# A change to a kernel

A Trainium2 kernel in Tile for eight cores. Each change is traced through the code before it is run; then its result is given, and at the end why.

## The inputs

From the reference program:

~~~python
kernel_name = 'mk_xattn_ffn_d1_seqx_r8_d9a661'
~~~

The reference program's inputs, by name, type and shape, before any split over the cores:

~~~text
x: bfloat16 [2, 512, 128]
ctx_1024: bfloat16 [2, 32, 128]
L0_xattn_Wq: bfloat16 [128, 128]
L0_xattn_Wk: bfloat16 [128, 128]
L0_xattn_Wv: bfloat16 [128, 128]
L0_xattn_Wo: bfloat16 [128, 128]
L0_xattn_bo: bfloat16 [128]
L0_ffn_centroids: bfloat16 [8, 128]
L0_ffn_gamma: bfloat16 [8, 128]
L0_ffn_beta: bfloat16 [8, 128]
L0_ffn_W1: bfloat16 [8, 512, 128]
L0_ffn_b1: bfloat16 [8, 512]
L0_ffn_W2: bfloat16 [8, 128, 512]
L0_ffn_b2: bfloat16 [8, 128]
~~~

## The kernel

This version passes the check below.

~~~python
import numpy as np
import ml_dtypes
from concourse import mybir
import concourse.bass as bass
BF = mybir.dt.bfloat16
F32 = mybir.dt.float32
U32 = mybir.dt.uint32
AF = mybir.ActivationFunctionType
ALU = mybir.AluOpType
AX = mybir.AxisListType
EPS = 1e-5
SCALE = float(np.float32(1.0) / np.sqrt(np.float32(8.0)))
NEG = -1e30
def input_shard_spec():
    return {
        "x": ("core_a", ("core_b", "hbm"), None),
        "ctx_1024": ("core_a", None, None),
    }
def _consts():
    p = np.arange(128)
    km8 = ((p[:, None] // 8) % 8 == np.arange(8)[None, :]).astype(np.float32)
    bm = (p[:, None] // 32 == np.arange(32)[None, :] // 8).astype(np.float32)
    iota = np.broadcast_to(np.arange(8)[None, :], (128, 8)).astype(np.float32)
    return np.concatenate([km8, bm, iota], axis=1).astype(ml_dtypes.bfloat16)
def kernel(tc, ins, outs):
    nc = tc.nc
    with tc.tile_pool(name="sb", bufs=1) as sb, \
         tc.tile_pool(name="wk", bufs=3) as wk, \
         tc.tile_pool(name="ps", bufs=1, space=bass.MemoryType.PSUM) as ps:
        with tc.manual_schedule():
            _body(tc, nc, ins, outs[0], sb, wk, ps)
def _body(tc, nc, ins, out, sb, wk, ps):
    a128 = _consts()
    d128 = nc.inline_tensor(a128, name="cst128")
    def T(shape, dt=BF, name=None):
        return sb.tile(shape, dt, name=name)
    def tp(shape, dt=BF, name=None):
        return ps.tile(shape, dt, name=name, tag="t", bufs=2)
    def hp(shape, dt=F32, name=None):
        return ps.tile(shape, dt, name=name, tag="h", bufs=3)
    V, A, P, PE = nc.vector, nc.scalar, nc.gpsimd, nc.tensor
    wq_n = T([128, 128], name="wq_n")
    nc.sync.dma_start(out=wq_n[:], in_=ins["L0_xattn_Wq"][:])
    xs = T([128, 128], name="xs")
    nc.sync.dma_start(out=xs[:], in_=ins["x"][0])
    pidt = T([32, 1], U32, name="pidt")
    nc.sync.dma_start(out=pidt[:], in_=nc.partition_id_tensor[:].broadcast_to([32, 1]))
    wk_n = T([128, 128], name="wk_n")
    A.dma_start(out=wk_n[:], in_=ins["L0_xattn_Wk"][:])
    ctx = T([32, 128], name="ctx")
    A.dma_start(out=ctx[:], in_=ins["ctx_1024"][0])
    wv_n = T([128, 128], name="wv_n")
    A.dma_start(out=wv_n[:], in_=ins["L0_xattn_Wv"][:])
    A.preload_act_table_set("natural_log_exp_and_others")
    ones = T([128, 128], name="ones")
    V.memset(ones[:], 1.0)
    ident = T([128, 128], name="ident")
    P.affine_select(out=ident[:], in_=ones[:], pattern=[[-1, 128]], base=0, channel_multiplier=1,
                    compare_op=ALU.is_equal, fill=0.0)
    c128 = T([128, a128.shape[1]], name="c128")
    P.dma_start(out=c128[:], in_=d128[:])
    sm = T([25, 128], name="sm")
    P.dma_start(out=sm[0:8], in_=ins["L0_ffn_centroids"][:])
    wo_n = T([128, 128], name="wo_n")
    P.dma_start(out=wo_n[:], in_=ins["L0_xattn_Wo"][:])
    R = T([32, 256], name="R")
    P.affine_select(out=R[:].rearrange("p (h k) -> p h k", k=32),
                    in_=ones[0:32, 0:32].unsqueeze(1).broadcast_to([32, 8, 32]),
                    pattern=[[0, 8], [-1, 32]], base=0, channel_multiplier=1,
                    compare_op=ALU.is_equal, fill=0.0)
    zer = T([32, 128], name="zer")
    V.memset(zer[:], 0.0)
    M0 = T([32, 128], name="M0")
    P.affine_select(out=M0[:], in_=zer[:], pattern=[[1, 128]], base=0, channel_multiplier=-1,
                    compare_op=ALU.is_ge, fill=NEG)
    P.dma_start(out=sm[24:25], in_=ins["L0_xattn_bo"][:].unsqueeze(0))
    P.dma_start(out=sm[8:16], in_=ins["L0_ffn_gamma"][:])
    P.dma_start(out=sm[16:24], in_=ins["L0_ffn_beta"][:])
    b1 = T([8, 512], name="b1")
    P.dma_start(out=b1[:], in_=ins["L0_ffn_b1"][:])
    b2 = T([1, 1024], name="b2")
    P.dma_start(out=b2[:], in_=ins["L0_ffn_b2"][:].rearrange("e d -> (e d)").unsqueeze(0))
    sel = T([128, 8, 128], name="sel")
    P.affine_select(out=sel[:], in_=ones[:].unsqueeze(1).broadcast_to([128, 8, 128]),
                    pattern=[[-1, 8], [0, 128]], base=0, channel_multiplier=1,
                    compare_op=ALU.is_equal, fill=0.0)
    w1T = T([128, 4096], name="w1T")
    for i in range(2):
        nc.sync.dma_start_transpose(
            out=w1T[:, i * 2048:(i + 1) * 2048].unsqueeze(1),
            in_=ins["L0_ffn_W1"][4 * i:4 * i + 4].rearrange("e f d -> (e f) d"))
    w2T = T([128, 4, 1024], name="w2T")
    nc.sync.dma_start_transpose(out=w2T[:], in_=ins["L0_ffn_W2"][:].rearrange("e d f -> (e d) f"))
    km8 = c128[:, 0:8]
    bm = c128[:, 8:40]
    cst = T([128, 4], F32, name="cst")
    V.memset(cst[:, 0:1], EPS)
    V.memset(cst[:, 1:2], float(np.log(SCALE)))
    V.memset(cst[:, 2:3], EPS * EPS)
    vx = T([128, 4, 32], name="vx")
    bM = T([128, 64], name="bM")
    V.memset(bM[:], 0.0)
    b1p = T([128, 512], name="b1p")
    V.memset(b1p[:], 0.0)
    dum = ps.tile([128, 128], F32, name="dum", tag="y", bufs=2)
    def warm(n):
        for _ in range(n):
            PE.matmul(dum[:], lhsT=ones[:], rhs=ones[:], start=True, stop=True)
    warm(18)
    pk = tp([128, 160], name="pk")
    PE.transpose(pk[:, 0:128], wk_n[:], ident[:])
    PE.transpose(pk[:, 128:160], ctx[:], ident[0:32, 0:32])
    wkT = T([128, 128], name="wkT")
    A.copy(wkT[:], pk[:, 0:128])
    ctxT = T([128, 4, 32], name="ctxT")
    A.copy(ctxT[:], pk[:, 128:160].unsqueeze(1).broadcast_to([128, 4, 32]))
    wsum = T([128, 1], F32, name="wsum")
    V.reduce_sum(wsum[:], wq_n[:], axis=AX.X)
    wqc = T([128, 128], name="wqc")
    V.scalar_tensor_tensor(wqc[:], wsum[:].broadcast_to([128, 128]), -1.0 / 128, wq_n[:], op0=ALU.mult, op1=ALU.add)
    st = T([128, 6], F32, name="st")
    mv = T([128, 2], F32, name="mv")
    V.bn_stats(st[:], xs[:])
    px = tp([128, 128], name="px")
    PE.transpose(px[:], xs[:], ident[:])
    xT = T([128, 128], name="xT")
    V.tensor_copy(xT[:], px[:])
    pq = hp([128, 128], BF, name="pq")
    PE.transpose(pq[:], wqc[:], ident[:])
    wqT = T([128, 128], name="wqT")
    A.copy(wqT[:], pq[:])
    pkt = hp([128, 32], name="pkt")
    PE.matmul(pkt[:], lhsT=wkT[:], rhs=ctxT[:, 0, :], start=True, stop=True)
    kbd = T([128, 8, 32], name="kbd")
    V.tensor_tensor(
        kbd[:], pkt[:].unsqueeze(1).broadcast_to([128, 8, 32]),
        km8.unsqueeze(2).broadcast_to([128, 8, 32]), op=ALU.mult)
    kbdf = kbd[:].rearrange("p h k -> p (h k)")
    pqt = hp([128, 128], F32, name="pqt")
    PE.matmul(pqt[:], lhsT=wqT[:], rhs=xT[:], start=True, stop=True)
    qT = T([128, 128], name="qT")
    A.copy(qT[:], pqt[:])
    V.bn_aggr(mv[:], st[:])
    lv = T([128, 1], F32, name="lv")
    A.activation(lv[:], mv[:, 1:2], AF.Ln, bias=cst[:, 0:1])
    rs = T([128, 1], F32, name="rs")
    A.activation(rs[:], lv[:], AF.Exp, scale=-0.5, bias=cst[:, 1:2])
    pa = T([32, 1], U32, name="pa")
    V.tensor_scalar(pa[:], pidt[:], 3, None, op0=ALU.bitwise_and)
    fl = T([32, 1], F32, name="fl")
    V.tensor_scalar(fl[:], pa[:], 0.0, None, op0=ALU.is_equal)
    msk = T([32, 128], name="msk")
    V.tensor_scalar(msk[:], M0[:], fl[:], None, op0=ALU.mult)
    sc = [hp([128, 256], name=f"sc{j}") for j in range(2)]
    for j in range(2):
        PE.matmul(sc[j][:], lhsT=msk[:], rhs=R[:], start=True, stop=False)
    for j in range(2):
        PE.matmul(sc[j][:], lhsT=qT[64 * j:64 * j + 64, :], rhs=kbdf[64 * j:64 * j + 64, :], start=False, stop=True)
    pv = tp([128, 128], name="pv")
    PE.transpose(pv[:], wv_n[:], ident[:])
    wvT = T([128, 128], name="wvT")
    V.tensor_copy(wvT[:], pv[:])
    psm = tp([128, 25], BF, name="psm")
    PE.transpose(psm[:, 0:8], sm[0:8], ident[0:8, 0:8])
    IC = T([128, 136], name="IC")
    P.tensor_copy(IC[:, 0:128], ident[:])
    A.copy(IC[:, 128:136], psm[:, 0:8])
    nm = T([128, 16], F32, name="nm")
    sd = T([128, 16, 32], F32, name="sd")
    pr = T([128, 16, 32], name="pr")
    for j in range(2):
        V.tensor_reduce(nm[:, 8 * j:8 * j + 8], sc[j][:].rearrange("p (h k) -> p h k", k=32), axis=AX.X, op=ALU.max)
    for j in range(2):
        V.tensor_tensor(sd[:, 8 * j:8 * j + 8, :], sc[j][:].rearrange("p (h k) -> p h k", k=32),
                        nm[:, 8 * j:8 * j + 8].unsqueeze(2).broadcast_to([128, 8, 32]), op=ALU.subtract)
    for j in range(2):
        A.activation(pr[:, 8 * j:8 * j + 8, :], sd[:, 8 * j:8 * j + 8, :], AF.Exp, scale=rs[:])
    pvr = tp([128, 4, 32], F32, name="pvr")
    PE.matmul(pvr[:], lhsT=ctxT[:].rearrange("p a b -> p (a b)"), rhs=wvT[:], start=True, stop=True)
    V.tensor_tensor(vx[:], pvr[:], bm.unsqueeze(1).broadcast_to([128, 4, 32]), op=ALU.mult)
    WW = T([128, 136], name="WW")
    pwo = tp([128, 128], BF, name="pwo")
    PE.transpose(pwo[:], wo_n[:], ident[:])
    warm(8)
    prf = pr[:].rearrange("p h k -> p (h k)")
    pT = T([128, 4, 128], name="pT")
    den = T([128, 16], F32, name="den")
    pps = []
    for j in range(2):
        pp = hp([128, 2, 128], BF, name=f"pp{j}")
        for g in range(2):
            PE.transpose(pp[:, g, :], prf[:, (2 * j + g) * 128:(2 * j + g + 1) * 128], ident[:])
        pps.append(pp)
        V.reduce_sum(den[:, 8 * j:8 * j + 8], pr[:, 8 * j:8 * j + 8, :], axis=AX.X)
    A.copy(pT[:, 0:2, :], pps[0][:])
    V.tensor_copy(pT[:, 2:4, :], pps[1][:])
    rec = T([128, 16], F32, name="rec")
    V.reciprocal(rec[:], den[:])
    A.copy(WW[:, 0:128], pwo[:])
    py = tp([128, 4, 32], F32, name="py")
    for g in range(4):
        PE.matmul(py[:, g, :], lhsT=pT[:, g, :], rhs=vx[:, g, :], start=True, stop=True)
    pw8 = tp([128, 16], F32, name="pw8")
    PE.matmul(pw8[:, 0:8], lhsT=wo_n[:], rhs=IC[:, 128:136], start=True, stop=True)
    PE.matmul(pw8[:, 8:16], lhsT=ones[:], rhs=IC[:, 128:136], start=True, stop=True)
    A.copy(WW[:, 128:136], pw8[:, 0:8])
    csum = T([128, 8], F32, name="csum")
    A.copy(csum[:], pw8[:, 8:16])
    yn = T([128, 128], name="yn")
    V.tensor_tensor(
        yn[:].rearrange("p (h e) -> p h e", e=8),
        py[:].rearrange("p g (h e) -> p (g h) e", e=8),
        rec[:].unsqueeze(2).broadcast_to([128, 16, 8]), op=ALU.mult)
    psm2 = hp([128, 25], BF, name="psm2")
    PE.transpose(psm2[:], sm[:], ident[0:25, 0:25])
    boB = T([128, 128], name="boB")
    A.copy(boB[:], psm2[:, 24:25].broadcast_to([128, 128]))
    x2 = ps.tile([128, 136], F32, name="x2", tag="x2")
    PE.matmul(x2[:], lhsT=xT[:], rhs=IC[:], start=True, stop=False)
    pyt = tp([128, 128], name="pyt")
    PE.transpose(pyt[:], yn[:], ident[:])
    yT = T([128, 128], name="yT")
    V.tensor_copy(yT[:], pyt[:])
    gT = T([128, 8], F32, name="gT")
    V.tensor_copy(gT[:], psm2[:, 8:16])
    V.tensor_copy(bM[:, 0:64:9], psm2[:, 16:24])
    PE.matmul(x2[:], lhsT=boB[:], rhs=IC[:], start=False, stop=False)
    PE.matmul(x2[:], lhsT=yT[:], rhs=WW[:], start=False, stop=True)
    pb = hp([8, 512], F32, name="pb")
    PE.matmul(pb[:], lhsT=ident[0:8, 0:8], rhs=b1[:], start=True, stop=False)
    for e in range(8):
        PE.matmul(pb[:], lhsT=bM[:, e * 8:e * 8 + 8], rhs=w1T[:, e * 512:(e + 1) * 512],
                  start=False, stop=(e == 7))
    w1g = T([128, 4096], name="w1g")
    def scale_w1(e, eng):
        sl = slice(e * 512, (e + 1) * 512)
        if eng is A:
            A.activation(w1g[:, sl], w1T[:, sl], AF.Copy, scale=gT[:, e:e + 1])
        else:
            eng.tensor_scalar_mul(w1g[:, sl], w1T[:, sl], gT[:, e:e + 1])
    scale_w1(0, A)
    scale_w1(4, P)
    scale_w1(5, P)
    scale_w1(6, P)
    scale_w1(7, P)
    st2 = T([128, 6], F32, name="st2")
    mv2 = T([128, 2], F32, name="mv2")
    V.bn_stats(st2[:], x2[:, 0:128])
    V.bn_aggr(mv2[:], st2[:])
    lv2 = T([128, 2], F32, name="lv2")
    r2 = T([128, 2], F32, name="r2")
    A.activation(lv2[:, 1:2], mv2[:, 1:2], AF.Ln, scale=1.0 + EPS, bias=cst[:, 2:3])
    A.activation(r2[:, 1:2], lv2[:, 1:2], AF.Exp, scale=-0.5)
    A.copy(b1p[0:8, :], pb[:])
    A.activation(lv2[:, 0:1], mv2[:, 1:2], AF.Ln, bias=cst[:, 0:1])
    A.activation(r2[:, 0:1], lv2[:, 0:1], AF.Exp, scale=-0.5)
    scale_w1(1, V)
    z = T([128, 128], name="z")
    V.tensor_scalar(z[:], x2[:, 0:128], mv2[:, 0:1], r2[:, 1:2], op0=ALU.subtract, op1=ALU.mult)
    ys = []
    def yinit(j):
        y = ps.tile([128, 4, 128], F32, name=f"y{j}", tag="y", bufs=2)
        PE.matmul(y[:], lhsT=ones[0:1, :], rhs=b2[:, j * 512:(j + 1) * 512], start=True, stop=False,
                  skip_group_check=True)
        ys.append(y)
    hs = {}
    def bias(e):
        h = hp([128, 4, 128], name=f"h{e}") if e % 5 < 3 else tp([128, 4, 128], F32, name=f"h{e}")
        hs[e] = h
        for c in range(4):
            PE.matmul(h[:, c, :], lhsT=b1p[:, c * 128:(c + 1) * 128], rhs=sel[:, e, :],
                      start=(c == 0), stop=False, skip_group_check=True)
    yinit(0)
    yinit(1)
    bias(0)
    bias(1)
    pz = tp([128, 128], name="pz")
    PE.transpose(pz[:], z[:], ident[:])
    bias(2)
    zT = T([128, 128], name="zT")
    V.tensor_copy(zT[:], pz[:])
    scale_w1(2, V)
    scale_w1(3, V)
    nmu = T([128, 1], F32, name="nmu")
    V.tensor_scalar_mul(nmu[:], mv2[:, 0:1], -1.0)
    S = T([128, 8], F32, name="S")
    V.scalar_tensor_tensor(S[:], csum[:], nmu[:], x2[:, 128:136], op0=ALU.mult, op1=ALU.add)
    mx = T([128, 8], F32, name="mx")
    V.max(mx[:], S[:])
    ix = T([128, 8], U32, name="ix")
    V.max_index(ix[:], mx[:], S[:])
    us = T([128, 1], F32, name="us")
    V.tensor_scalar(us[:], mx[:, 0:1], r2[:, 0:1], -80.0, op0=ALU.mult, op1=ALU.max)
    ue = T([128, 1], F32, name="ue")
    A.activation(ue[:], us[:], AF.Exp, scale=-1.0)
    ixf = T([128, 1], F32, name="ixf")
    V.tensor_copy(ixf[:], ix[:, 0:1])
    r1p = T([128, 1], F32, name="r1p")
    V.tensor_scalar_add(r1p[:], r2[:, 0:1], 1.0)
    mb = T([128, 1], F32, name="mb")
    V.tensor_tensor(mb[:], nmu[:], r2[:, 0:1], op=ALU.mult)
    V.tensor_scalar_add(ue[:], ue[:], 1.0)
    al = T([128, 1], F32, name="al")
    V.reciprocal(al[:], ue[:])
    iota = T([128, 8], F32, name="iota")
    P.tensor_copy(iota[:], c128[:, 40:48])
    gate = T([128, 8], F32, name="gate")
    V.tensor_scalar(gate[:], iota[:], ixf[:], al[:], op0=ALU.is_equal, op1=ALU.mult)
    acc = T([128, 128], F32, name="acc")
    V.tensor_scalar(acc[:], x2[:, 0:128], r1p[:], mb[:], op0=ALU.mult, op1=ALU.add)
    res = T([128, 128], name="res")
    def up(e):
        h = hs[e]
        for c in range(4):
            o = e * 512 + c * 128
            PE.matmul(h[:, c, :], lhsT=w1g[:, o:o + 128], rhs=zT[:], start=False, stop=(c == 3),
                      skip_group_check=True)
        a = wk.tile([128, 4, 128], BF, name=f"a{e}", tag="a", bufs=3)
        if e in (2, 5):
            V.tensor_scalar_max(a[:], h[:], 0.0)
        else:
            A.activation(a[:], h[:], AF.Relu)
        return a
    def down(e, a):
        y = ys[e // 4]
        for c in range(4):
            PE.matmul(y[:, e % 4, :], lhsT=a[:, c, :], rhs=w2T[:, c, e * 128:(e + 1) * 128],
                      start=False, stop=(c == 3), skip_group_check=True)
        dst = res if e == 7 else acc
        V.scalar_tensor_tensor(dst[:], y[:, e % 4, :], gate[:, e:e + 1], acc[:],
                               op0=ALU.mult, op1=ALU.add)
    aa = {}
    aa[0] = up(0)
    aa[1] = up(1)
    bias(3)
    bias(4)
    for e in range(8):
        if e + 2 < 8:
            aa[e + 2] = up(e + 2)
        down(e, aa[e])
        if e + 5 < 8:
            bias(e + 5)
    every = T([128, 8, 128], name="every")
    with tc.collective(replica_groups=[list(range(8))], shared_outs=[every[:]], sems=1) as cc:
        (recv,) = cc.sems
        cc.remote_dma_broadcast_einops(every[:], res[:], remote_sem=recv, repeat="R p f -> S p R f")
        cc.wait_inc(recv, 16, acquire=[every[:]])
    nc.sync.dma_start(out=out.rearrange("b (r p) f -> p (b r) f", p=128), in_=every[:])
~~~

## The check

Each version is built for the chip and then run in the instruction-level simulator with its race detector on. The run must end, and the outputs must be finite and agree with the reference within bounds. A version can fail by a data race, a semaphore race, a deadlock, NaN or inf, wrong values, a read of memory that it has not written, or a refusal by the build. The simulator fills memory that was never written with NaN and refuses most reads of bytes that still belong to an earlier tile. Tile gives a tile its slot at its first write; tiles of one tag take their slots in the order in which the code first writes them, while other ready work may be reordered; a deadlock over slots is found when the kernel is built.

## Change 1, to the kernel above

~~~diff
--- before.py
+++ after.py
@@ -16,12 +16,6 @@
         "x": ("core_a", ("core_b", "hbm"), None),
         "ctx_1024": ("core_a", None, None),
     }
-def _consts():
-    p = np.arange(128)
-    km8 = ((p[:, None] // 8) % 8 == np.arange(8)[None, :]).astype(np.float32)
-    bm = (p[:, None] // 32 == np.arange(32)[None, :] // 8).astype(np.float32)
-    iota = np.broadcast_to(np.arange(8)[None, :], (128, 8)).astype(np.float32)
-    return np.concatenate([km8, bm, iota], axis=1).astype(ml_dtypes.bfloat16)
 def kernel(tc, ins, outs):
     nc = tc.nc
     with tc.tile_pool(name="sb", bufs=1) as sb, \
@@ -30,8 +24,6 @@
         with tc.manual_schedule():
             _body(tc, nc, ins, outs[0], sb, wk, ps)
 def _body(tc, nc, ins, out, sb, wk, ps):
-    a128 = _consts()
-    d128 = nc.inline_tensor(a128, name="cst128")
     def T(shape, dt=BF, name=None):
         return sb.tile(shape, dt, name=name)
     def tp(shape, dt=BF, name=None):
@@ -39,132 +31,160 @@
     def hp(shape, dt=F32, name=None):
         return ps.tile(shape, dt, name=name, tag="h", bufs=3)
     V, A, P, PE = nc.vector, nc.scalar, nc.gpsimd, nc.tensor
+    ones = T([128, 128], name="ones")
+    V.memset(ones[:], 1.0)
+    ctx = T([128, 128], name="ctx")
+    V.memset(ctx[:], 0.0)
+    smc = T([128, 128], name="smc")
+    V.memset(smc[:], 0.0)
+    smg = T([128, 128], name="smg")
+    V.memset(smg[:], 0.0)
+    zer = T([128, 128], name="zer")
+    V.memset(zer[:], 0.0)
+    b2p = T([128, 128], name="b2p")
+    V.memset(b2p[:], 0.0)
+    b1p = T([128, 512], name="b1p")
+    V.memset(b1p[:], 0.0)
+    cst = T([128, 3], F32, name="cst")
+    V.memset(cst[:, 0:1], EPS)
+    V.memset(cst[:, 1:2], float(np.log(SCALE)))
+    V.memset(cst[:, 2:3], EPS * EPS)
+    iota = T([128, 8], F32, name="iota")
+    for e in range(8):
+        V.memset(iota[:, e:e + 1], float(e))
     wq_n = T([128, 128], name="wq_n")
     nc.sync.dma_start(out=wq_n[:], in_=ins["L0_xattn_Wq"][:])
+    wk_n = T([128, 128], name="wk_n")
+    A.dma_start(out=wk_n[:], in_=ins["L0_xattn_Wk"][:])
+    A.preload_act_table_set("natural_log_exp_and_others")
     xs = T([128, 128], name="xs")
     nc.sync.dma_start(out=xs[:], in_=ins["x"][0])
-    pidt = T([32, 1], U32, name="pidt")
-    nc.sync.dma_start(out=pidt[:], in_=nc.partition_id_tensor[:].broadcast_to([32, 1]))
-    wk_n = T([128, 128], name="wk_n")
-    A.dma_start(out=wk_n[:], in_=ins["L0_xattn_Wk"][:])
-    ctx = T([32, 128], name="ctx")
-    A.dma_start(out=ctx[:], in_=ins["ctx_1024"][0])
+    pidt = T([128, 1], U32, name="pidt")
+    nc.sync.dma_start(out=pidt[:], in_=nc.partition_id_tensor[:].broadcast_to([128, 1]))
     wv_n = T([128, 128], name="wv_n")
-    A.dma_start(out=wv_n[:], in_=ins["L0_xattn_Wv"][:])
-    A.preload_act_table_set("natural_log_exp_and_others")
-    ones = T([128, 128], name="ones")
-    V.memset(ones[:], 1.0)
+    nc.sync.dma_start(out=wv_n[:], in_=ins["L0_xattn_Wv"][:])
+    nc.sync.dma_start(out=smc[0:8], in_=ins["L0_ffn_centroids"][:])
+    w1T = []
+    for i in range(4):
+        w = T([128, 1024], name=f"w1T{i}")
+        nc.sync.dma_start_transpose(
+            out=w[:].unsqueeze(1), in_=ins["L0_ffn_W1"][2 * i:2 * i + 2].rearrange("e f d -> (e f) d"))
+        w1T.append(w)
+    w2T = []
+    for i in range(2):
+        w = T([128, 4, 512], name=f"w2T{i}")
+        nc.sync.dma_start_transpose(
+            out=w[:], in_=ins["L0_ffn_W2"][4 * i:4 * i + 4].rearrange("e d f -> (e d) f"))
+        w2T.append(w)
+    P.dma_start(out=ctx[0:32], in_=ins["ctx_1024"][0])
     ident = T([128, 128], name="ident")
     P.affine_select(out=ident[:], in_=ones[:], pattern=[[-1, 128]], base=0, channel_multiplier=1,
                     compare_op=ALU.is_equal, fill=0.0)
-    c128 = T([128, a128.shape[1]], name="c128")
-    P.dma_start(out=c128[:], in_=d128[:])
-    sm = T([25, 128], name="sm")
-    P.dma_start(out=sm[0:8], in_=ins["L0_ffn_centroids"][:])
     wo_n = T([128, 128], name="wo_n")
     P.dma_start(out=wo_n[:], in_=ins["L0_xattn_Wo"][:])
-    R = T([32, 256], name="R")
+    kmg = T([128, 4, 4], name="kmg")
+    P.affine_select(out=kmg[:], in_=ones[:, 0:16].rearrange("p (g h) -> p g h", h=4),
+                    pattern=[[-32, 4], [-8, 4]], base=0, channel_multiplier=1,
+                    compare_op=ALU.is_ge, fill=0.0)
+    P.affine_select(out=kmg[:], in_=kmg[:], pattern=[[32, 4], [8, 4]], base=7, channel_multiplier=-1,
+                    compare_op=ALU.is_ge, fill=0.0)
+    R = T([128, 256], name="R")
     P.affine_select(out=R[:].rearrange("p (h k) -> p h k", k=32),
-                    in_=ones[0:32, 0:32].unsqueeze(1).broadcast_to([32, 8, 32]),
+                    in_=ones[:, 0:32].unsqueeze(1).broadcast_to([128, 8, 32]),
                     pattern=[[0, 8], [-1, 32]], base=0, channel_multiplier=1,
                     compare_op=ALU.is_equal, fill=0.0)
-    zer = T([32, 128], name="zer")
-    V.memset(zer[:], 0.0)
-    M0 = T([32, 128], name="M0")
+    M0 = T([128, 128], name="M0")
     P.affine_select(out=M0[:], in_=zer[:], pattern=[[1, 128]], base=0, channel_multiplier=-1,
                     compare_op=ALU.is_ge, fill=NEG)
-    P.dma_start(out=sm[24:25], in_=ins["L0_xattn_bo"][:].unsqueeze(0))
-    P.dma_start(out=sm[8:16], in_=ins["L0_ffn_gamma"][:])
-    P.dma_start(out=sm[16:24], in_=ins["L0_ffn_beta"][:])
-    b1 = T([8, 512], name="b1")
-    P.dma_start(out=b1[:], in_=ins["L0_ffn_b1"][:])
-    b2 = T([1, 1024], name="b2")
-    P.dma_start(out=b2[:], in_=ins["L0_ffn_b2"][:].rearrange("e d -> (e d)").unsqueeze(0))
+    P.affine_select(out=M0[:], in_=M0[:], pattern=[[0, 128]], base=31, channel_multiplier=-1,
+                    compare_op=ALU.is_ge, fill=0.0)
+    bm = T([128, 4, 8], name="bm")
+    P.affine_select(out=bm[:], in_=ones[:, 0:32].rearrange("p (g h) -> p g h", h=8),
+                    pattern=[[-32, 4], [0, 8]], base=0, channel_multiplier=1,
+                    compare_op=ALU.is_ge, fill=0.0)
+    P.affine_select(out=bm[:], in_=bm[:], pattern=[[32, 4], [0, 8]], base=31, channel_multiplier=-1,
+                    compare_op=ALU.is_ge, fill=0.0)
+    bmf = bm[:].rearrange("p g e -> p (g e)")
+    IC = T([128, 136], name="IC")
+    P.tensor_copy(IC[:, 0:128], ident[:])
+    P.dma_start(out=b2p[0:8], in_=ins["L0_ffn_b2"][:])
+    P.dma_start(out=b1p[0:8], in_=ins["L0_ffn_b1"][:])
     sel = T([128, 8, 128], name="sel")
     P.affine_select(out=sel[:], in_=ones[:].unsqueeze(1).broadcast_to([128, 8, 128]),
                     pattern=[[-1, 8], [0, 128]], base=0, channel_multiplier=1,
                     compare_op=ALU.is_equal, fill=0.0)
-    w1T = T([128, 4096], name="w1T")
-    for i in range(2):
-        nc.sync.dma_start_transpose(
-            out=w1T[:, i * 2048:(i + 1) * 2048].unsqueeze(1),
-            in_=ins["L0_ffn_W1"][4 * i:4 * i + 4].rearrange("e f d -> (e f) d"))
-    w2T = T([128, 4, 1024], name="w2T")
-    nc.sync.dma_start_transpose(out=w2T[:], in_=ins["L0_ffn_W2"][:].rearrange("e d f -> (e d) f"))
-    km8 = c128[:, 0:8]
-    bm = c128[:, 8:40]
-    cst = T([128, 4], F32, name="cst")
-    V.memset(cst[:, 0:1], EPS)
-    V.memset(cst[:, 1:2], float(np.log(SCALE)))
-    V.memset(cst[:, 2:3], EPS * EPS)
-    vx = T([128, 4, 32], name="vx")
-    bM = T([128, 64], name="bM")
-    V.memset(bM[:], 0.0)
-    b1p = T([128, 512], name="b1p")
-    V.memset(b1p[:], 0.0)
+    P.dma_start(out=smg[16:17], in_=ins["L0_xattn_bo"][:].unsqueeze(0))
+    P.dma_start(out=smg[0:8], in_=ins["L0_ffn_gamma"][:])
+    P.dma_start(out=smg[8:16], in_=ins["L0_ffn_beta"][:])
     dum = ps.tile([128, 128], F32, name="dum", tag="y", bufs=2)
     def warm(n):
         for _ in range(n):
             PE.matmul(dum[:], lhsT=ones[:], rhs=ones[:], start=True, stop=True)
-    warm(18)
-    pk = tp([128, 160], name="pk")
+    warm(21)
+    pk = tp([128, 256], name="pk")
     PE.transpose(pk[:, 0:128], wk_n[:], ident[:])
-    PE.transpose(pk[:, 128:160], ctx[:], ident[0:32, 0:32])
-    wkT = T([128, 128], name="wkT")
-    A.copy(wkT[:], pk[:, 0:128])
-    ctxT = T([128, 4, 32], name="ctxT")
-    A.copy(ctxT[:], pk[:, 128:160].unsqueeze(1).broadcast_to([128, 4, 32]))
     wsum = T([128, 1], F32, name="wsum")
     V.reduce_sum(wsum[:], wq_n[:], axis=AX.X)
     wqc = T([128, 128], name="wqc")
     V.scalar_tensor_tensor(wqc[:], wsum[:].broadcast_to([128, 128]), -1.0 / 128, wq_n[:], op0=ALU.mult, op1=ALU.add)
+    kmr = T([128, 4], F32, name="kmr")
+    V.tensor_reduce(kmr[:], kmg[:].rearrange("p g h -> p h g"), axis=AX.X, op=ALU.add)
+    pq = tp([128, 128], BF, name="pq")
+    PE.transpose(pq[:], wqc[:], ident[:])
+    pc = hp([128, 128], BF, name="pc")
+    PE.transpose(pc[:], ctx[:], ident[:])
+    px = hp([128, 128], BF, name="px")
+    PE.transpose(px[:], xs[:], ident[:])
+    wkT = T([128, 128], name="wkT")
+    A.copy(wkT[:], pk[:, 0:128])
+    ctxT = T([128, 4, 32], name="ctxT")
+    A.copy(ctxT[:], pc[:, 0:32].unsqueeze(1).broadcast_to([128, 4, 32]))
+    wqT = T([128, 128], name="wqT")
+    V.tensor_copy(wqT[:], pq[:])
+    xT = T([128, 128], name="xT")
+    V.tensor_copy(xT[:], px[:])
+    warm(2)
+    pkt = hp([128, 32], name="pkt")
+    PE.matmul(pkt[:], lhsT=wkT[:], rhs=ctxT[:, 0, :], start=True, stop=True)
+    warm(1)
+    pqt = tp([128, 128], F32, name="pqt")
+    PE.matmul(pqt[:], lhsT=wqT[:], rhs=xT[:], start=True, stop=True)
+    pa = T([128, 1], U32, name="pa")
+    V.tensor_scalar(pa[:], pidt[:], 3, None, op0=ALU.bitwise_and)
+    kbd = T([128, 4, 32], name="kbd")
+    V.tensor_tensor(
+        kbd[:], pkt[:].unsqueeze(1).broadcast_to([128, 4, 32]),
+        kmr[:].unsqueeze(2).broadcast_to([128, 4, 32]), op=ALU.mult)
+    kbdf = kbd[:].rearrange("p h k -> p (h k)")
+    qT = T([128, 128], name="qT")
+    A.copy(qT[:], pqt[:])
+    fl = T([128, 1], F32, name="fl")
+    V.tensor_scalar(fl[:], pa[:], 0.0, None, op0=ALU.is_equal)
+    msk = T([128, 128], name="msk")
+    V.tensor_scalar(msk[:], M0[:], fl[:], None, op0=ALU.mult)
     st = T([128, 6], F32, name="st")
     mv = T([128, 2], F32, name="mv")
     V.bn_stats(st[:], xs[:])
-    px = tp([128, 128], name="px")
-    PE.transpose(px[:], xs[:], ident[:])
-    xT = T([128, 128], name="xT")
-    V.tensor_copy(xT[:], px[:])
-    pq = hp([128, 128], BF, name="pq")
-    PE.transpose(pq[:], wqc[:], ident[:])
-    wqT = T([128, 128], name="wqT")
-    A.copy(wqT[:], pq[:])
-    pkt = hp([128, 32], name="pkt")
-    PE.matmul(pkt[:], lhsT=wkT[:], rhs=ctxT[:, 0, :], start=True, stop=True)
-    kbd = T([128, 8, 32], name="kbd")
-    V.tensor_tensor(
-        kbd[:], pkt[:].unsqueeze(1).broadcast_to([128, 8, 32]),
-        km8.unsqueeze(2).broadcast_to([128, 8, 32]), op=ALU.mult)
-    kbdf = kbd[:].rearrange("p h k -> p (h k)")
-    pqt = hp([128, 128], F32, name="pqt")
-    PE.matmul(pqt[:], lhsT=wqT[:], rhs=xT[:], start=True, stop=True)
-    qT = T([128, 128], name="qT")
-    A.copy(qT[:], pqt[:])
     V.bn_aggr(mv[:], st[:])
     lv = T([128, 1], F32, name="lv")
     A.activation(lv[:], mv[:, 1:2], AF.Ln, bias=cst[:, 0:1])
     rs = T([128, 1], F32, name="rs")
     A.activation(rs[:], lv[:], AF.Exp, scale=-0.5, bias=cst[:, 1:2])
-    pa = T([32, 1], U32, name="pa")
-    V.tensor_scalar(pa[:], pidt[:], 3, None, op0=ALU.bitwise_and)
-    fl = T([32, 1], F32, name="fl")
-    V.tensor_scalar(fl[:], pa[:], 0.0, None, op0=ALU.is_equal)
-    msk = T([32, 128], name="msk")
-    V.tensor_scalar(msk[:], M0[:], fl[:], None, op0=ALU.mult)
     sc = [hp([128, 256], name=f"sc{j}") for j in range(2)]
     for j in range(2):
-        PE.matmul(sc[j][:], lhsT=msk[:], rhs=R[:], start=True, stop=False)
-    for j in range(2):
-        PE.matmul(sc[j][:], lhsT=qT[64 * j:64 * j + 64, :], rhs=kbdf[64 * j:64 * j + 64, :], start=False, stop=True)
+        PE.matmul(sc[j][:], lhsT=msk[:], rhs=R[:], start=True, stop=False, skip_group_check=True)
+    for g in range(4):
+        r = slice(32 * g, 32 * g + 32)
+        PE.matmul(sc[g // 2][:, (g % 2) * 128:(g % 2) * 128 + 128], lhsT=qT[r, :], rhs=kbdf[r, :],
+                  start=False, stop=True, skip_group_check=True)
     pv = tp([128, 128], name="pv")
     PE.transpose(pv[:], wv_n[:], ident[:])
     wvT = T([128, 128], name="wvT")
-    V.tensor_copy(wvT[:], pv[:])
-    psm = tp([128, 25], BF, name="psm")
-    PE.transpose(psm[:, 0:8], sm[0:8], ident[0:8, 0:8])
-    IC = T([128, 136], name="IC")
-    P.tensor_copy(IC[:, 0:128], ident[:])
+    A.copy(wvT[:], pv[:])
+    psm = tp([128, 128], BF, name="psm")
+    PE.transpose(psm[:], smc[:], ident[:])
     A.copy(IC[:, 128:136], psm[:, 0:8])
+    warm(6)
     nm = T([128, 16], F32, name="nm")
     sd = T([128, 16, 32], F32, name="sd")
     pr = T([128, 16, 32], name="pr")
@@ -173,15 +193,23 @@
     for j in range(2):
         V.tensor_tensor(sd[:, 8 * j:8 * j + 8, :], sc[j][:].rearrange("p (h k) -> p h k", k=32),
                         nm[:, 8 * j:8 * j + 8].unsqueeze(2).broadcast_to([128, 8, 32]), op=ALU.subtract)
-    for j in range(2):
-        A.activation(pr[:, 8 * j:8 * j + 8, :], sd[:, 8 * j:8 * j + 8, :], AF.Exp, scale=rs[:])
     pvr = tp([128, 4, 32], F32, name="pvr")
     PE.matmul(pvr[:], lhsT=ctxT[:].rearrange("p a b -> p (a b)"), rhs=wvT[:], start=True, stop=True)
-    V.tensor_tensor(vx[:], pvr[:], bm.unsqueeze(1).broadcast_to([128, 4, 32]), op=ALU.mult)
+    vx = T([128, 4, 32], name="vx")
+    V.tensor_tensor(vx[:], pvr[:], bmf.unsqueeze(1).broadcast_to([128, 4, 32]), op=ALU.mult)
     WW = T([128, 136], name="WW")
     pwo = tp([128, 128], BF, name="pwo")
     PE.transpose(pwo[:], wo_n[:], ident[:])
-    warm(8)
+    A.copy(WW[:, 0:128], pwo[:])
+    pw8 = tp([128, 16], F32, name="pw8")
+    PE.matmul(pw8[:, 0:8], lhsT=wo_n[:], rhs=IC[:, 128:136], start=True, stop=True)
+    PE.matmul(pw8[:, 8:16], lhsT=ones[:], rhs=IC[:, 128:136], start=True, stop=True)
+    csum = T([128, 8], F32, name="csum")
+    A.copy(WW[:, 128:136], pw8[:, 0:8])
+    A.copy(csum[:], pw8[:, 8:16])
+    for j in range(2):
+        A.activation(pr[:, 8 * j:8 * j + 8, :], sd[:, 8 * j:8 * j + 8, :], AF.Exp, scale=rs[:])
+    warm(12)
     prf = pr[:].rearrange("p h k -> p (h k)")
     pT = T([128, 4, 128], name="pT")
     den = T([128, 16], F32, name="den")
@@ -192,57 +220,50 @@
             PE.transpose(pp[:, g, :], prf[:, (2 * j + g) * 128:(2 * j + g + 1) * 128], ident[:])
         pps.append(pp)
         V.reduce_sum(den[:, 8 * j:8 * j + 8], pr[:, 8 * j:8 * j + 8, :], axis=AX.X)
+        if j == 0:
+            x2 = ps.tile([128, 136], F32, name="x2", tag="x2")
+            PE.matmul(x2[:], lhsT=xT[:], rhs=IC[:], start=True, stop=False)
+            warm(2)
     A.copy(pT[:, 0:2, :], pps[0][:])
     V.tensor_copy(pT[:, 2:4, :], pps[1][:])
     rec = T([128, 16], F32, name="rec")
     V.reciprocal(rec[:], den[:])
-    A.copy(WW[:, 0:128], pwo[:])
+    psm2 = tp([128, 128], BF, name="psm2")
+    PE.transpose(psm2[:], smg[:], ident[:])
+    boB = T([128, 128], name="boB")
+    A.copy(boB[:], psm2[:, 16:17].broadcast_to([128, 128]))
+    gT = T([128, 16], F32, name="gT")
+    A.copy(gT[:], psm2[:, 0:16])
+    warm(2)
     py = tp([128, 4, 32], F32, name="py")
     for g in range(4):
         PE.matmul(py[:, g, :], lhsT=pT[:, g, :], rhs=vx[:, g, :], start=True, stop=True)
-    pw8 = tp([128, 16], F32, name="pw8")
-    PE.matmul(pw8[:, 0:8], lhsT=wo_n[:], rhs=IC[:, 128:136], start=True, stop=True)
-    PE.matmul(pw8[:, 8:16], lhsT=ones[:], rhs=IC[:, 128:136], start=True, stop=True)
-    A.copy(WW[:, 128:136], pw8[:, 0:8])
-    csum = T([128, 8], F32, name="csum")
-    A.copy(csum[:], pw8[:, 8:16])
     yn = T([128, 128], name="yn")
     V.tensor_tensor(
         yn[:].rearrange("p (h e) -> p h e", e=8),
         py[:].rearrange("p g (h e) -> p (g h) e", e=8),
         rec[:].unsqueeze(2).broadcast_to([128, 16, 8]), op=ALU.mult)
-    psm2 = hp([128, 25], BF, name="psm2")
-    PE.transpose(psm2[:], sm[:], ident[0:25, 0:25])
-    boB = T([128, 128], name="boB")
-    A.copy(boB[:], psm2[:, 24:25].broadcast_to([128, 128]))
-    x2 = ps.tile([128, 136], F32, name="x2", tag="x2")
-    PE.matmul(x2[:], lhsT=xT[:], rhs=IC[:], start=True, stop=False)
+    ys = [ps.tile([128, 4, 128], F32, name=f"y{j}", tag="y", bufs=2) for j in range(2)]
+    def yinit(e):
+        PE.matmul(ys[e % 2][:, e // 2, :], lhsT=sel[:, e, :], rhs=b2p[:], start=(e // 2 == 0), stop=False,
+                  skip_group_check=True)
+    PE.matmul(x2[:], lhsT=boB[:], rhs=IC[:], start=False, stop=False)
+    for e in range(6):
+        yinit(e)
     pyt = tp([128, 128], name="pyt")
     PE.transpose(pyt[:], yn[:], ident[:])
     yT = T([128, 128], name="yT")
     V.tensor_copy(yT[:], pyt[:])
-    gT = T([128, 8], F32, name="gT")
-    V.tensor_copy(gT[:], psm2[:, 8:16])
-    V.tensor_copy(bM[:, 0:64:9], psm2[:, 16:24])
-    PE.matmul(x2[:], lhsT=boB[:], rhs=IC[:], start=False, stop=False)
+    for e in range(6, 8):
+        yinit(e)
     PE.matmul(x2[:], lhsT=yT[:], rhs=WW[:], start=False, stop=True)
-    pb = hp([8, 512], F32, name="pb")
-    PE.matmul(pb[:], lhsT=ident[0:8, 0:8], rhs=b1[:], start=True, stop=False)
-    for e in range(8):
-        PE.matmul(pb[:], lhsT=bM[:, e * 8:e * 8 + 8], rhs=w1T[:, e * 512:(e + 1) * 512],
-                  start=False, stop=(e == 7))
-    w1g = T([128, 4096], name="w1g")
-    def scale_w1(e, eng):
-        sl = slice(e * 512, (e + 1) * 512)
-        if eng is A:
-            A.activation(w1g[:, sl], w1T[:, sl], AF.Copy, scale=gT[:, e:e + 1])
-        else:
-            eng.tensor_scalar_mul(w1g[:, sl], w1T[:, sl], gT[:, e:e + 1])
-    scale_w1(0, A)
-    scale_w1(4, P)
-    scale_w1(5, P)
-    scale_w1(6, P)
-    scale_w1(7, P)
+    hs = {}
+    def bias(e):
+        h = hp([128, 4, 128], name=f"h{e}") if e % 5 < 3 else tp([128, 4, 128], F32, name=f"h{e}")
+        hs[e] = h
+        for c in range(4):
+            PE.matmul(h[:, c, :], lhsT=b1p[:, c * 128:(c + 1) * 128], rhs=sel[:, e, :],
+                      start=(c == 0), stop=False, skip_group_check=True)
     st2 = T([128, 6], F32, name="st2")
     mv2 = T([128, 2], F32, name="mv2")
     V.bn_stats(st2[:], x2[:, 0:128])
@@ -251,43 +272,36 @@
     r2 = T([128, 2], F32, name="r2")
     A.activation(lv2[:, 1:2], mv2[:, 1:2], AF.Ln, scale=1.0 + EPS, bias=cst[:, 2:3])
     A.activation(r2[:, 1:2], lv2[:, 1:2], AF.Exp, scale=-0.5)
-    A.copy(b1p[0:8, :], pb[:])
     A.activation(lv2[:, 0:1], mv2[:, 1:2], AF.Ln, bias=cst[:, 0:1])
     A.activation(r2[:, 0:1], lv2[:, 0:1], AF.Exp, scale=-0.5)
-    scale_w1(1, V)
-    z = T([128, 128], name="z")
-    V.tensor_scalar(z[:], x2[:, 0:128], mv2[:, 0:1], r2[:, 1:2], op0=ALU.subtract, op1=ALU.mult)
-    ys = []
-    def yinit(j):
-        y = ps.tile([128, 4, 128], F32, name=f"y{j}", tag="y", bufs=2)
-        PE.matmul(y[:], lhsT=ones[0:1, :], rhs=b2[:, j * 512:(j + 1) * 512], start=True, stop=False,
-                  skip_group_check=True)
-        ys.append(y)
-    hs = {}
-    def bias(e):
-        h = hp([128, 4, 128], name=f"h{e}") if e % 5 < 3 else tp([128, 4, 128], F32, name=f"h{e}")
-        hs[e] = h
-        for c in range(4):
-            PE.matmul(h[:, c, :], lhsT=b1p[:, c * 128:(c + 1) * 128], rhs=sel[:, e, :],
-                      start=(c == 0), stop=False, skip_group_check=True)
-    yinit(0)
-    yinit(1)
-    bias(0)
-    bias(1)
-    pz = tp([128, 128], name="pz")
-    PE.transpose(pz[:], z[:], ident[:])
-    bias(2)
-    zT = T([128, 128], name="zT")
-    V.tensor_copy(zT[:], pz[:])
-    scale_w1(2, V)
-    scale_w1(3, V)
     nmu = T([128, 1], F32, name="nmu")
     V.tensor_scalar_mul(nmu[:], mv2[:, 0:1], -1.0)
     S = T([128, 8], F32, name="S")
     V.scalar_tensor_tensor(S[:], csum[:], nmu[:], x2[:, 128:136], op0=ALU.mult, op1=ALU.add)
+    z = T([128, 128], name="z")
+    V.tensor_scalar(z[:], x2[:, 0:128], mv2[:, 0:1], r2[:, 1:2], op0=ALU.subtract, op1=ALU.mult)
+    for e in range(3):
+        bias(e)
+    pz = tp([128, 128], name="pz")
+    bias(3)
+    PE.transpose(pz[:], z[:], ident[:])
     mx = T([128, 8], F32, name="mx")
     V.max(mx[:], S[:])
     ix = T([128, 8], U32, name="ix")
+    zT = T([128, 128], name="zT")
+    zTe = {e: T([128, 128], name=f"zT{e}") for e in range(8)}
+    def affine(e, eng, src):
+        if eng is A:
+            A.activation(zTe[e][:], src, AF.Identity, scale=gT[:, e:e + 1], bias=gT[:, 8 + e:9 + e])
+        else:
+            eng.tensor_scalar(zTe[e][:], src, gT[:, e:e + 1], gT[:, 8 + e:9 + e], op0=ALU.mult, op1=ALU.add)
+    affine(0, V, pz[:])
+    affine(1, A, pz[:])
+    V.tensor_copy(zT[:], pz[:])
+    affine(2, V, zT[:])
+    affine(3, V, zT[:])
+    for e in range(4, 8):
+        affine(e, P, zT[:])
     V.max_index(ix[:], mx[:], S[:])
     us = T([128, 1], F32, name="us")
     V.tensor_scalar(us[:], mx[:, 0:1], r2[:, 0:1], -80.0, op0=ALU.mult, op1=ALU.max)
@@ -302,44 +316,51 @@
     V.tensor_scalar_add(ue[:], ue[:], 1.0)
     al = T([128, 1], F32, name="al")
     V.reciprocal(al[:], ue[:])
-    iota = T([128, 8], F32, name="iota")
-    P.tensor_copy(iota[:], c128[:, 40:48])
     gate = T([128, 8], F32, name="gate")
-    V.tensor_scalar(gate[:], iota[:], ixf[:], al[:], op0=ALU.is_equal, op1=ALU.mult)
     acc = T([128, 128], F32, name="acc")
-    V.tensor_scalar(acc[:], x2[:, 0:128], r1p[:], mb[:], op0=ALU.mult, op1=ALU.add)
     res = T([128, 128], name="res")
+    def relu(eng, dst, src):
+        if eng is A:
+            A.activation(dst, src, AF.Relu)
+        else:
+            V.tensor_scalar_max(dst, src, 0.0)
     def up(e):
         h = hs[e]
         for c in range(4):
-            o = e * 512 + c * 128
-            PE.matmul(h[:, c, :], lhsT=w1g[:, o:o + 128], rhs=zT[:], start=False, stop=(c == 3),
+            o = (e % 2) * 512 + c * 128
+            PE.matmul(h[:, c, :], lhsT=w1T[e // 2][:, o:o + 128], rhs=zTe[e][:], start=False, stop=(c == 3),
                       skip_group_check=True)
-        a = wk.tile([128, 4, 128], BF, name=f"a{e}", tag="a", bufs=3)
-        if e in (2, 5):
-            V.tensor_scalar_max(a[:], h[:], 0.0)
-        else:
-            A.activation(a[:], h[:], AF.Relu)
-        return a
+        if e == 7:
+            a = [wk.tile([128, 2, 128], BF, name=f"a{e}{i}", tag=f"al{i}", bufs=1) for i in range(2)]
+            relu(A, a[0][:], h[:, 0:2, :])
+            relu(V, a[1][:], h[:, 2:4, :])
+            return [a[0][:, 0, :], a[0][:, 1, :], a[1][:, 0, :], a[1][:, 1, :]]
+        a = wk.tile([128, 4, 128], BF, name=f"a{e}", tag="a", bufs=4)
+        relu(V if e in (2, 5) else A, a[:], h[:])
+        return [a[:, c, :] for c in range(4)]
     def down(e, a):
-        y = ys[e // 4]
+        y = ys[e % 2]
         for c in range(4):
-            PE.matmul(y[:, e % 4, :], lhsT=a[:, c, :], rhs=w2T[:, c, e * 128:(e + 1) * 128],
+            PE.matmul(y[:, e // 2, :], lhsT=a[c], rhs=w2T[e // 4][:, c, (e % 4) * 128:(e % 4 + 1) * 128],
                       start=False, stop=(c == 3), skip_group_check=True)
+    def comb(e):
         dst = res if e == 7 else acc
-        V.scalar_tensor_tensor(dst[:], y[:, e % 4, :], gate[:, e:e + 1], acc[:],
+        V.scalar_tensor_tensor(dst[:], ys[e % 2][:, e // 2, :], gate[:, e:e + 1], acc[:],
                                op0=ALU.mult, op1=ALU.add)
     aa = {}
     aa[0] = up(0)
     aa[1] = up(1)
-    bias(3)
     bias(4)
+    aa[2] = up(2)
+    V.tensor_scalar(gate[:], iota[:], ixf[:], al[:], op0=ALU.is_equal, op1=ALU.mult)
+    V.tensor_scalar(acc[:], x2[:, 0:128], r1p[:], mb[:], op0=ALU.mult, op1=ALU.add)
     for e in range(8):
-        if e + 2 < 8:
-            aa[e + 2] = up(e + 2)
         down(e, aa[e])
         if e + 5 < 8:
             bias(e + 5)
+        if e + 3 < 8:
+            aa[e + 3] = up(e + 3)
+        comb(e)
     every = T([128, 8, 128], name="every")
     with tc.collective(replica_groups=[list(range(8))], shared_outs=[every[:]], sems=1) as cc:
         (recv,) = cc.sems
~~~

### Trace

1. Hunks in order.
 - `_consts`/`c128` go. `kmg`, `kmr`, `bm` and `iota` are built on chip. `ctx`, `smc`, `smg`, `zer`, `b2p`, `b1p` are zeroed to 128 partitions, then all but `zer` are partly loaded by DMA.
 - `w1T` becomes four tiles and `w2T` two, still transposed on the sync queue. `pidt`, `M0`, `R`, `msk` grow to 128 partitions.
 - Prologue: tag t and tag h tiles are reordered, and `kbd` shrinks to [128,4,32].
 - Scores: two K=64 matmuls become four K=32 matmuls into `sc[g // 2]`.
 - `x2` opens earlier. `yinit` now runs per expert into `ys[e % 2]`.
 - `w1g` and `pb` go; `zTe[e]` applies gamma and beta. `pz` is created before `bias(3)`.
 - FFN loop: three-deep `up`, tag a with bufs 4, split `a7`, and `comb` separate from `down`.

2. Masks. `kmg` keeps 1 where p-32g-8h >= 0 and 7-p+32g+8h >= 0, so p=45 keeps g=1, h=1. `kmr` sums over g and gives 1 where (p//8)%4 == h. `bm` keeps g == p//32. `M0` holds NEG where j < p, and the second select zeroes p > 31. `R` has no ones for p > 31. `iota` is memset column by column as 0..7. These match the removed constants, and each in-place select is a tracked dependency on one engine.

3. Padded loads. Is an unwritten row read? `ctx`, `smc`, `smg`, `b1p` and `b2p` each have a whole-tile `V.memset(..., 0.0)` before the partial DMA, so the full 128-row transposes and K=128 matmuls read zeros beyond the loaded rows. `smg` rows are gamma 0-7, beta 8-15, bo 16. `gT` takes columns 0:16 and `boB` column 16. Closed.

4. Weights. For e=5, `w1T[2]` at offset 512 holds expert 5, because tile 2 loaded experts 4 and 5. `w2T[1][:, c, 128:256]` is also expert 5. e=0 and e=7 give offsets 0/512 and 0/384. Indices agree. All transposes stay on one stream.

5. Tag t, two slots, in first-write order: pk, pq, pqt, pv, psm, pvr, pwo, pw8, psm2, py, pyt, h3, pz, h4. Each needs the tile two back released, if the slots pass in turn: `wkT` frees pk for pqt; `wqT` frees pq; `qT` frees pqt; `wvT`, the `IC` copy, `vx`, the `WW` copy and `csum` free the next ones; `boB` and `gT` free psm2 for pyt; `yn` frees py for h3; `yT` frees pyt for pz. Does creating `pz` before `bias(3)` invert anything? The slot comes at first write, and h3 is written first, so the order is h3, pz. h4 takes pz's slot after `affine(0)`, `affine(1)` and the `zT` copy, none of which needs h4. No cycle.

6. Tag h, three slots: pc, px, pkt, sc0, sc1, pp0, pp1, h0, h1, h2, h5, h6, h7. sc0 waits for `ctxT`, sc1 for `xT`, pp0 for `kbd`, pp1 for the `sd` read of sc0. h5 waits for the relu of h0, issued before. No cycle. Banks total 2+3+2+1 = 8.

7. Tag y. `dum` and `ys` share two slots. The last `warm(2)` precedes the first `yinit`, so `dum` can be released for `ys[1]`. `start=(e // 2 == 0)` makes e=0 and e=1 the only bit-clearing writes in their banks. e=2..7 find their columns clear and overwrite, and `down` then adds. Values are b2[e] through `sel[:, e, :]`.

8. Scores. First, `PE.matmul(sc[j][:], lhsT=msk[:], rhs=R[:], start=True, ...)` runs with K=128 and sets bits for 256 columns. Then:
 - g=0: rows 0-31, sc0 columns 0:128.
 - g=1: rows 32-63, sc0 columns 128:256.
 - g=2: rows 64-95, sc1 columns 0:128.
 - g=3: rows 96-127, sc1 columns 128:256.
 Arithmetic: rows 32g..32g+31 hold heads 4g..4g+3 and `kmr` picks the head within the group, so the values are right and the bits accumulate.

9. Question: what orders g=0 against g=1? Their row groups are disjoint (row tiles 0 and 32), both write all 128 output partitions, and both hit the one 2 KiB bank of sc0. The Trainium skill's TensorE page says matmuls whose K=32 slices land in distinct row groups run concurrently, starting about 4 ns apart. They start and end in program order, yet their streams of 128 columns overlap. The PSUM page says different row tiles may not access one bank at the same time, that software must synchronise them, and that such writes into one bank × quadrant raise a collision at four or more fp32 columns. Here there are 128, and disjoint columns do not help.

10. Does anything between them wait? The loop issues g=0 and g=1 back to back with nothing between, and both depend on the same `qT` and `kbd`. Tile's bank tracking gives two TensorE instructions queue order only, and its own table excepts exactly two writes from different row tiles into one bank. The pair g=2, g=3 on sc1 repeats the pattern.

11. Is the removed form different? It sent rows 0-63 to sc0 and rows 64-127 to sc1, so concurrent row tiles had separate banks. The new loop loses that separation. The K=128 mask matmul covers every row group, so it adds no pair of its own.

12. `x2`: opened with `start=True` after pp0 in its own bank; `boB` and `yT` add later, and `IC` was filled by P and A before. Closed.

13. `affine`: e=0 (V) and e=1 (A) read pz in one bank, two engines, which Tile serialises. Experts 4-7 run on P from SBUF `zT` with two fp32 pointer scalars, so no PSUM reaches GpSimd. Identity appears as filler in every activation set. Beta applied before W1 replaces the `pb` term.

14. Loop. Trip e=0: down(0), h5, up(3), comb(0). e=2: down(2) writes ys0 after comb(0)'s tracked bank read; up(5) relu is on V ahead of comb(2) and needs h5. a4 needs a0, released by down(0). Trip e=7: a7's halves use tags al0 and al1; down(7), then comb(7) writes `res`. No cycle and no wrong tile. The collective is unchanged.

15. Weighing. Values, slots and initialisation close. The one fault is in step 9: g=0/g=1 on sc0 and g=2/g=3 on sc1, unordered row-tile writes into one PSUM bank, which would be met in the score phase on every core. The remaining doubt is whether the detector treats matmuls on one queue as ordered. The forecast is a PSUM bank conflict.

Verdict before the run: it fails with a data race (chance of passing: 37 in 100).

### Result

The version failed with a data race.

~~~text
concourse.bass_interp.WorkerRaceCondition: Worker process crashed during simulation: 1 (exit code 1), 2 (exit code 1), 3 (exit code 1), 4 (exit code 1), 5 (exit code 1), 6 (exit code 1), 7 (exit code 1), 8 (exit code 1)
Worker 1 raised bass_rust.PsumBankConflict: PSUM bank conflict (core 0): PE WRITE(sc0_252) and the earlier PE WRITE(sc0_252) both use PSUM bank 4, partitions 0-31, and nothing orders them: the earlier instruction is PE instruction #66 and engine PE is only synchronized with PE instructions through #60. PSUM collision: two Tensor Engine matmuls from different row tiles (stationary operands at SBUF partitions 0 and 32, tiling mode 32x128) write the same PSUM bank quadrant (partitions 0-127 and 0-127) without ordering. The PE array runs different row tiles of one tiling mode concurrently; on trn2 [cut]
Prior Instruction I-256 :  PE Matmult out=[dt.float32@sc0_252_set:[[256, 128], [1, 128]]] in=[dt.bfloat16@kbd_236_set:[[128, 32], [1, 128]], dt.bfloat16@qT_238_set:[[128, 32], [1, 128]]] start_tensor_calc=False stop_tensor_calc=True tile_size=(32, 128) tile_position=(0, 0) ldweights=False  layer=timed_kernel
Current Instruction I-257 :  PE Matmult out=[dt.float32@sc0_252_set+128:[[256, 128], [1, 128]]] in=[dt.bfloat16@kbd_236_set+4096:[[128, 32], [1, 128]], dt.bfloat16@qT_238_set+4096:[[128, 32], [1, 128]]] start_tensor_calc=False stop_tensor_calc=True tile_size=(32, 128) tile_position=(32, 0) ldweights=False  update:S[PE_88]+=4 layer=timed_kernel
Prior Instruction Traceback:
File "kernel.py", line 25, in kernel
_body(tc, nc, ins, outs[0], sb, wk, ps)
File "kernel.py", line 178, in _body
PE.matmul(sc[g // 2][:, (g % 2) * 128:(g % 2) * 128 + 128], lhsT=qT[r, :], rhs=kbdf[r, :],
~~~

## Trying a fix

Step 9 found this fault. The message names its first pair: I-256 (g=0, row tile 0) and I-257 (g=1, row tile 32), both writing `sc0_252` in bank 4. The repair must remove concurrent row tiles; `kmg` already holds the mask for full K=128 score matmuls, which also cures the `sc1` pair.

~~~diff
--- before.py
+++ after.py
@@ -128,6 +128,4 @@
     wqc = T([128, 128], name="wqc")
     V.scalar_tensor_tensor(wqc[:], wsum[:].broadcast_to([128, 128]), -1.0 / 128, wq_n[:], op0=ALU.mult, op1=ALU.add)
-    kmr = T([128, 4], F32, name="kmr")
-    V.tensor_reduce(kmr[:], kmg[:].rearrange("p g h -> p h g"), axis=AX.X, op=ALU.add)
     pq = tp([128, 128], BF, name="pq")
     PE.transpose(pq[:], wqc[:], ident[:])
@@ -152,8 +150,8 @@
     pa = T([128, 1], U32, name="pa")
     V.tensor_scalar(pa[:], pidt[:], 3, None, op0=ALU.bitwise_and)
-    kbd = T([128, 4, 32], name="kbd")
+    kbd = T([128, 16, 32], name="kbd")
     V.tensor_tensor(
-        kbd[:], pkt[:].unsqueeze(1).broadcast_to([128, 4, 32]),
-        kmr[:].unsqueeze(2).broadcast_to([128, 4, 32]), op=ALU.mult)
+        kbd[:], pkt[:].unsqueeze(1).broadcast_to([128, 16, 32]),
+        kmg[:].rearrange("p g h -> p (g h)").unsqueeze(2).broadcast_to([128, 16, 32]), op=ALU.mult)
     kbdf = kbd[:].rearrange("p h k -> p (h k)")
     qT = T([128, 128], name="qT")
@@ -174,7 +172,6 @@
     for j in range(2):
         PE.matmul(sc[j][:], lhsT=msk[:], rhs=R[:], start=True, stop=False, skip_group_check=True)
-    for g in range(4):
-        r = slice(32 * g, 32 * g + 32)
-        PE.matmul(sc[g // 2][:, (g % 2) * 128:(g % 2) * 128 + 128], lhsT=qT[r, :], rhs=kbdf[r, :],
+    for j in range(2):
+        PE.matmul(sc[j][:], lhsT=qT[:], rhs=kbdf[:, j * 256:(j + 1) * 256],
                   start=False, stop=True, skip_group_check=True)
     pv = tp([128, 128], name="pv")
~~~

Every score matmul now covers all 128 rows, so no two row tiles meet in a bank. Column block 4g+h of `kbd` is nonzero only on that head's eight rows, so the sums are unchanged, and the two halves cover 16 heads. `kbd` grows to 1 KiB per partition, and its readers and slot order stay the same. The main risk is a later fault that the crash hid, in the expert loop or in bf16 rounding of `zTe`; the trace found none there. Chance of passing: 86 in 100.

The patched version passed the check.

The run confirms that full K=128 score matmuls remove both pairs of row tiles and keep the values; it was not on a chip. The patch cures the fault and gives up the K=32 slices, `kmr` and the four-head `kbd`. "The repair must remove concurrent row tiles" is too strong: the message objects to one bank "without ordering", so separate banks, as in the kernel before the change, or an ordering between the writes would also do.

## Why change 1 failed

The deciding rule is in the message and on the Trainium skill's PSUM page: different row tiles may not write one PSUM bank at the same time, and software must order them. Before the change, rows 0-63 went to `sc[0]` and rows 64-127 to `sc[1]`, so concurrent row tiles had separate banks. A chip would be harmed: that page measures error 1004 at four or more fp32 columns per matmul.

The trace in hindsight. The forecast was right. Steps 8 to 10 decided it, and they hold. Step 2 is loose where it says that the masks match the removed constants: `bm` and `iota` do, but `kmr` has four columns and tests (p//8)%4, where `km8` had eight and tested (p//8)%8. In the failing version, which stopped before its outputs were compared, the values would come out right only through the per-g slices of step 8; in the patched version `kmg` itself separates all 16 heads. The failing run stopped at `sc0`, so the pair on `sc1` was not reported. The failing version was built, and the build is where a deadlock over slots is found, so the finding of no cycle in steps 5 and 6 held. In step 5, "Each needs the tile two back released" is not true of h4: the tile two back is h3, which is released only by the relu of `up(3)`, after `bias(4)`. As the end of that step says, h4 takes the slot of pz. The FFN loop of step 14 was not shown to be reached by the failing run; the patched version keeps those lines and passed.

To carry over. When a change splits a matmul's contraction into slices of fewer than 128 partitions, list each slice's tiling mode, start partition, output bank and output quadrants: writes from different row tiles of one tiling mode into the same bank and 32-partition quadrant need an ordering between them, or the outputs must be moved apart, for example to separate PSUM banks.
